# A change to a kernel

A Trainium2 kernel in Tile for eight cores. Each change is traced through the code before it is run; then its result is given, and at the end why.

## The inputs

From the reference program:

~~~python
kernel_name = 'mk_adj_ffn_d1_adj_r2_ac410e'
~~~

The reference program's inputs, by name, type and shape, before any split over the cores:

~~~text
x: bfloat16 [1354, 512]
adj: bfloat16 [1354, 1354]
L0_gnn_weight: bfloat16 [512, 512]
L0_gnn_bias: bfloat16 [512]
L0_ffn_norm_w: bfloat16 [512]
L0_ffn_w_macro: bfloat16 [4, 512]
L0_ffn_w_micro: bfloat16 [4, 2, 512]
L0_ffn_w1: bfloat16 [8, 1024, 512]
L0_ffn_w2: bfloat16 [8, 512, 1024]
~~~

## The kernel

This version passes the check below.

~~~python
import concourse.bass as bass
from concourse import mybir
BF = mybir.dt.bfloat16
F32 = mybir.dt.float32
ACT = mybir.ActivationFunctionType
OP = mybir.AluOpType
AX = mybir.AxisListType
ET = mybir.EngineType
G8 = [list(range(8))]
N, D, E, F = 1354, 512, 8, 1024
T, C = 85, 64
TP = 86
JT = [128] * 10 + [74]
EULER = 2.718281828459045
DA = 256
def input_shard_spec():
    return {}
def kernel(tc, ins, outs):
    nc = tc.nc
    PSUM = bass.MemoryType.PSUM
    with (
        tc.tile_pool(name="sb", bufs=1) as sb,
        tc.tile_pool(name="mm", bufs=4, space=PSUM) as pmm,
        tc.tile_pool(name="mp", bufs=2, space=PSUM) as pmp,
        tc.tile_pool(name="zt", bufs=2, space=PSUM) as pzt,
        tc.manual_schedule(engines={ET.PE, ET.DVE, ET.Activation, ET.Pool, ET.SP}),
    ):
        body(nc, tc, ins, outs, sb, pmm, pmp, pzt)
def body(nc, tc, ins, outs, sb, pmm, pmp, pzt):
    x, adj = ins["x"], ins["adj"]
    wg, bg = ins["L0_gnn_weight"], ins["L0_gnn_bias"]
    nw, wma, wmi = ins["L0_ffn_norm_w"], ins["L0_ffn_w_macro"], ins["L0_ffn_w_micro"]
    w1, w2 = ins["L0_ffn_w1"], ins["L0_ffn_w2"]
    out = outs[0]
    pe, dve, act, pool = nc.tensor, nc.vector, nc.scalar, nc.gpsimd
    def mm():
        return pmm.tile([128, 512], F32, name="mm", tag="mm")
    def tpt():
        return pmm.tile([128, 1024], BF, name="tpt", tag="mm")
    def mpt():
        return pmp.tile([128, 512], F32, name="mp", tag="mp")
    def ztt():
        return pzt.tile([128, 512], F32, name="zt", tag="zt")
    def mat(o, lhsT, rhs, start, stop):
        pe.matmul(o, lhsT=lhsT, rhs=rhs, start=start, stop=stop, skip_group_check=True)
    pact = act.partition_id()
    xa = sb.tile([128, 11, D], BF, name="xa")
    adjr = sb.tile([T, 2, N], BF, name="adjr")
    xo = sb.tile([T, 2, D], BF, name="xo")
    wgs = sb.tile([128, 4, D], BF, name="wgs")
    r13 = sb.tile([13, D], BF, name="r13")
    bgs = sb.tile([1, D], BF, name="bgs")
    w1n = sb.tile([128, 8, D], BF, name="w1n")
    w2n = sb.tile([128, 4, F], BF, name="w2n")
    def load_x(eng, a, b):
        eng.dma_start(out=xa[:, a:b, :], in_=x[a * 128 : b * 128, :].rearrange("(t p) d -> p t d", p=128))
    load_x(nc.sync, 0, 2)
    load_x(nc.sync, 2, 4)
    pw = nc.sync.snap(nc.sync.partition_id())
    load_x(nc.sync, 8, 10)
    nc.sync.dma_start(out=xa[:74, 10, :], in_=x[1280:1354, :])
    nc.sync.dma_start(out=wgs[:], in_=wg[:, :].rearrange("(k p) d -> p k d", p=128))
    nc.sync.dma_start(out=w1n[:], in_=w1[bass.ds(pw, 1), :, :].rearrange("o (t p) d -> p (o t) d", p=128))
    nc.sync.dma_start(out=w2n[:], in_=w2[bass.ds(pw, 1), :, :].rearrange("o (t p) f -> p (o t) f", p=128))
    rs_a = act.snap((pact * 1184) // 7)
    act.dma_start(out=adjr[:], in_=adj[bass.ds(rs_a, 170), :].rearrange("(p h) j -> p h j", h=2))
    load_x(act, 4, 6)
    load_x(act, 6, 8)
    act.dma_start(out=xo[:], in_=x[bass.ds(rs_a, 170), :].rearrange("(p h) d -> p h d", h=2))
    zero = sb.tile([128, D], BF, name="zero")
    dve.memset(zero[:], 0.0)
    ident = sb.tile([128, 128], BF, name="ident")
    pool.memset(ident[:], 0.0)
    pool.affine_select(out=ident[:], in_=ident[:], compare_op=OP.not_equal, fill=1.0, base=0,
                       pattern=[[-1, 128]], channel_multiplier=1)
    eps5 = sb.tile([128, 1], F32, name="eps5")
    pool.memset(eps5[:], 1e-5)
    pool.dma_start(out=r13[0:4, :], in_=wma[:, :])
    pool.dma_start(out=r13[4:12, :], in_=wmi[:, :, :].rearrange("g e d -> (g e) d"))
    pool.dma_start(out=r13[12:13, :], in_=nw[:].unsqueeze(0))
    pool.dma_start(out=bgs[:], in_=bg[:].unsqueeze(0))
    eps6 = sb.tile([128, 1], F32, name="eps6")
    pool.memset(eps6[:], 1e-6)
    ones = sb.tile([128, 170], BF, name="ones")
    pool.memset(ones[:], 1.0)
    omean = sb.tile([128, 128], BF, name="omean")
    pool.memset(omean[:], -1.0 / D)
    tri = sb.tile([T, T], BF, name="tri")
    pool.affine_select(out=tri[:], in_=ones[:T, :T], compare_op=OP.is_ge, fill=0.0, base=0,
                       pattern=[[1, T]], channel_multiplier=-1)
    iot = sb.tile([T, C], BF, name="iot")
    pool.iota(iot[:], pattern=[[1, C]], base=1, channel_multiplier=0, allow_small_or_imprecise_dtypes=True)
    tie = sb.tile([T, 4, 4], F32, name="tie")
    pool.memset(tie[:], 0.0)
    pool.affine_select(out=tie[:], in_=tie[:], compare_op=OP.is_gt, fill=1e-37, base=0,
                       pattern=[[1, 4], [-1, 4]], channel_multiplier=0)
    eul = sb.tile([T, 2, 8], F32, name="eul")
    pool.memset(eul[:], EULER)
    wx = [sb.tile([128, 4, 25], BF, name=f"wx{L}") for L in range(2)]
    pool.memset(wx[0][:, :, 12:13], -1.0 / D)
    pool.memset(wx[1][:, :, 12:13], 0.0)
    warm = sb.tile([128, 1], F32, name="warm")
    act.activation(warm[:], eps5[:], ACT.Sqrt)
    def pe_warm(n):
        w = ztt()
        for i in range(n):
            mat(w[:], zero[:, 0:128], zero[:], True, True)
    st = sb.tile([128, 11, 6], F32, name="st")
    mv = sb.tile([128, 11, 2], F32, name="mv")
    acc = sb.tile([128, 11, 2], F32, name="acc")
    junk = sb.tile([128, D], BF, name="junk")
    rst = sb.tile([128, 11], F32, name="rst")
    adjT = sb.tile([128, 11, 2, T], BF, name="adjT")
    adjS = sb.tile([128, 11, 2 * T], BF, name="adjS")
    def stats(j):
        P = JT[j]
        dve.bn_stats(st[:P, j, :], xa[:P, j, :])
        dve.bn_aggr(mv[:P, j, :], st[:P, j, :])
    def stats_act(j):
        P = JT[j]
        act.activation(junk[:P, :], xa[:P, j, :], ACT.Identity, accum_out=acc[:P, j, 0:1])
        act.activation(junk[:P, :], xa[:P, j, :], ACT.Square, accum_out=acc[:P, j, 1:2])
        pool.tensor_tensor(mv[:P, j, 0:1], acc[:P, j, 0:1], acc[:P, j, 0:1], OP.mult)
        pool.tensor_scalar(mv[:P, j, 0:1], mv[:P, j, 0:1], 1.0 / (D * D), None, OP.mult)
        pool.tensor_scalar(mv[:P, j, 1:2], acc[:P, j, 1:2], 1.0 / D, None, OP.mult)
        pool.tensor_tensor(mv[:P, j, 1:2], mv[:P, j, 1:2], mv[:P, j, 0:1], OP.subtract)
    def sqrt(j0, j1):
        P = JT[j0]
        act.activation(rst[:P, j0:j1], mv[:P, j0:j1, 1], ACT.Sqrt, bias=eps5[:P, :])
    def recip(j0, j1):
        P = JT[j0]
        dve.reciprocal(rst[:P, j0:j1], rst[:P, j0:j1])
    def scale(eng, *js):
        for j in js:
            P = JT[j]
            eng.tensor_scalar(adjS[:P, j, :], adjT[:P, j].rearrange("p h t -> p (h t)"), rst[:P, j : j + 1], None, OP.mult)
    def adj_tr(a, b):
        t = tpt()
        P = JT[a]
        for j in range(a, b):
            for h in range(2):
                o = ((j - a) * 2 + h) * TP
                pe.transpose(t[:P, o : o + T], adjr[:, h, j * 128 : j * 128 + P], ident[:T, :T])
        act.copy(adjT[:P, a:b].rearrange("p j h t -> p (j h) t"),
                 t[:P, 0 : (b - a) * 2 * TP].rearrange("p (j t) -> p j t", t=TP)[:, :, 0:T])
    ax = [mm(), mm()]
    def ax_mm(*js):
        for j in js:
            P = JT[j]
            for k in range(4):
                mat(ax[k // 2][:, (k % 2) * 170 : (k % 2) * 170 + 170], xa[:P, j, k * 128 : (k + 1) * 128],
                    adjS[:P, j], j == 0 and k % 2 == 0, j == 10)
    pe_warm(10)
    stats(0)
    stats(1)
    stats(2)
    stats_act(3)
    sqrt(0, 3)
    recip(0, 3)
    adj_tr(0, 4)
    sqrt(3, 4)
    scale(pool, 0, 1, 2)
    stats(4)
    recip(3, 4)
    scale(pool, 3)
    adj_tr(4, 8)
    stats(5)
    sqrt(4, 6)
    adj_tr(8, 10)
    adj_tr(10, 11)
    ax_mm(0, 1, 2, 3)
    stats(8)
    recip(4, 6)
    scale(pool, 4, 5)
    sqrt(8, 9)
    stats_act(9)
    stats(6)
    recip(8, 9)
    scale(pool, 8)
    ax_mm(4, 5, 8)
    wrT = sb.tile([128, 4, 13], F32, name="wrT")
    t = tpt()
    for k in range(4):
        pe.transpose(t[:, k * 14 : k * 14 + 13], r13[:, k * 128 : (k + 1) * 128], ident[:13, :13])
    wrf = sb.tile([128, 4, 12], F32, name="wrf")
    stats(7)
    sqrt(9, 10)
    sqrt(6, 8)
    dve.tensor_copy(wrT[:], t[:, 0:56].rearrange("p (k c) -> p k c", c=14)[:, :, 0:13])
    recip(9, 10)
    scale(pool, 9)
    stats(10)
    sqrt(10, 11)
    recip(6, 8)
    scale(dve, 6, 7)
    xtp = [ztt(), ztt()]
    for db in range(4):
        o = (db % 2) * 170
        mat(xtp[db // 2][:, o : o + 170], bgs[0:1, db * 128 : (db + 1) * 128], ones[0:1, 0:170], db % 2 == 0, False)
        for h in range(2):
            mat(xtp[db // 2][:, o + h * T : o + h * T + T], xo[:, h, db * 128 : (db + 1) * 128], ident[:T, :T], False, False)
    ax_mm(9, 6, 7)
    recip(10, 11)
    scale(dve, 10)
    ax_mm(10)
    pool.tensor_tensor(wrf[:], wrT[:, :, 0:12], wrT[:, :, 12:13].to_broadcast([128, 4, 12]), OP.mult)
    pool.tensor_copy(wx[1][:, :, 0:12], wrf[:])
    pool.tensor_tensor(wx[1][:, :, 13:25], wrf[:], wx[1][:, :, 0:12], OP.subtract)
    wcm = mm()
    for k in range(4):
        mat(wcm[0:1, :], omean[:, 0:1], wgs[:, k, :], k == 0, k == 3)
    wm = mm()
    for k in range(4):
        mat(wm[:, 0:25], omean[:], wx[1][:, k, :], k == 0, k == 3)
    axT = sb.tile([128, 4, 2 * T], BF, name="axT")
    act.copy(axT[:, 0:2, :].rearrange("p k t -> p (k t)"), ax[0][:, 0:340])
    dve.tensor_copy(axT[:, 2:4, :].rearrange("p k t -> p (k t)"), ax[1][:, 0:340])
    wcs = sb.tile([1, D], BF, name="wcs")
    act.copy(wcs[:], wcm[0:1, :])
    cm = mm()
    for k in range(4):
        mat(cm[0:1, 0:170], ones[:, 0:1], axT[:, k, :], k == 0, k == 3)
    wms = sb.tile([128, 25], F32, name="wms")
    wc = sb.tile([128, 4, 12], F32, name="wc")
    dve.tensor_copy(wms[:], wm[:, 0:25])
    cs = sb.tile([1, 2 * T], BF, name="cs")
    dve.tensor_copy(cs[:], cm[0:1, 0:170])
    pool.tensor_tensor(wms[:, 0:12], wms[:, 0:12], wms[:, 13:25], OP.add)
    pool.tensor_tensor(wc[:], wrf[:], wms[:, 0:12].unsqueeze(1).to_broadcast([128, 4, 12]), OP.add)
    pool.tensor_copy(wx[0][:, :, 0:12], wc[:])
    pool.tensor_tensor(wx[0][:, :, 13:25], wc[:], wx[0][:, :, 0:12], OP.subtract)
    for db in range(4):
        o = (db % 2) * 170
        for k in range(4):
            mat(xtp[db // 2][:, o : o + 170], wgs[:, k, db * 128 : (db + 1) * 128], axT[:, k, :], False, False)
        if db % 2:
            for d2 in (db - 1, db):
                o = (d2 % 2) * 170
                mat(xtp[db // 2][:, o : o + 170], wcs[0:1, d2 * 128 : (d2 + 1) * 128], cs[:], False, True)
    w1T = sb.tile([128, 4, F], BF, name="w1T")
    w2T = sb.tile([128, 8, D], BF, name="w2T")
    def w_tr(i, t):
        if i < 4:
            for f in range(8):
                pe.transpose(t[:, f * 128 : (f + 1) * 128], w1n[:, f, i * 128 : (i + 1) * 128], ident[:])
        else:
            f0 = 2 * (i - 4)
            for f in range(2):
                for k in range(4):
                    pe.transpose(t[:, f * 512 + k * 128 : f * 512 + (k + 1) * 128],
                                 w2n[:, k, (f0 + f) * 128 : (f0 + f + 1) * 128], ident[:])
    def w_out(i, t, eng):
        f0 = 2 * (i - 4)
        dst = w1T[:, i, :] if i < 4 else w2T[:, f0 : f0 + 2, :].rearrange("p f d -> p (f d)")
        if eng is act:
            act.copy(dst, t[:])
        else:
            eng.tensor_copy(dst, t[:])
    sel_st = [dict(), dict()]
    def evac_zT(L, zt):
        s = sel_st[L]
        s["zT"] = sb.tile([128, 4, 2 * T], BF, name=f"zT{L}")
        return s["zT"]
    def logits(L, lg, ks, first, last):
        zT = sel_st[L]["zT"]
        for h in range(2):
            for k in ks:
                mat(lg[:T, h * 32 : h * 32 + 25], zT[:, k, h * T : (h + 1) * T], wx[L][:, k, :],
                    first and h == 0 and k == ks[0], last and k == ks[-1])
    def select(L, lg, between, after):
        s = sel_st[L]
        ls = sb.tile([T, 2, 12], F32, name=f"ls{L}")
        df = sb.tile([T, 2, 4, 4], F32, name=f"df{L}")
        rank = sb.tile([T, 2, 4], F32, name=f"rank{L}")
        sel = sb.tile([T, 2, 4, 2], F32, name=f"sel{L}")
        mask = sb.tile([T, 2, 4, 2], BF, name=f"mask{L}")
        lgv = lg[:T, 0:64].rearrange("p (h c) -> p h c", h=2)
        lo = s["lo"] = sb.tile([T, 2, 13], F32, name=f"lo{L}")
        dve.tensor_copy(lo[:], lgv[:, :, 12:25])
        dve.tensor_tensor(ls[:], lgv[:, :, 0:12], lo[:, :, 1:13], OP.add)
        l = ls[:, :, 0:4]
        m = ls[:, :, 4:12].rearrange("p h (g e) -> p h g e", e=2)
        dve.tensor_tensor(df[:], l.unsqueeze(2).to_broadcast([T, 2, 4, 4]), l.unsqueeze(3).to_broadcast([T, 2, 4, 4]), OP.subtract)
        dve.tensor_tensor(sel[:, :, :, 0], m[:, :, :, 0], m[:, :, :, 1], OP.is_ge)
        dve.tensor_tensor(df[:], df[:], tie[:].unsqueeze(1).to_broadcast([T, 2, 4, 4]), OP.is_ge)
        dve.tensor_tensor(sel[:, :, :, 1], m[:, :, :, 0], m[:, :, :, 1], OP.is_lt)
        dve.tensor_reduce(rank[:], df[:], AX.X, OP.add)
        dve.scalar_tensor_tensor(mask[:], rank[:].unsqueeze(3).to_broadcast([T, 2, 4, 2]), 2.0, sel[:], OP.is_lt, OP.mult)
        mk = mask[:].rearrange("p h g e -> p h (g e)")
        between()
        cum = mm()
        mat(cum[:T, 0:8], tri[:], mk[:, 0, :], True, True)
        mat(cum[:T, 8:16], tri[:], mk[:, 1, :], True, False)
        mat(cum[:T, 8:16], ones[:T, :T], mk[:, 0, :], False, True)
        pos = sb.tile([T, 2, 8], BF, name=f"pos{L}")
        S = sb.tile([T, 2, 4, 8, 16], BF, name=f"S{L}")
        after()
        dve.tensor_tensor(pos[:], cum[:T, 0:16].rearrange("p (h e) -> p h e", h=2), mk, OP.mult)
        s.update(ls=ls, l=l, m=m, rank=rank, sel=sel, pos=pos, S=S)
    def onehot(L, h, eng=dve, s0=0, s1=4):
        s = sel_st[L]
        sh = [T, s1 - s0, 8, 16]
        eng.tensor_tensor(s["S"][:, h, s0:s1], s["pos"][:, h, :].unsqueeze(1).unsqueeze(3).to_broadcast(sh),
                          iot[:].rearrange("p (s c) -> p s c", c=16)[:, s0:s1].unsqueeze(2).to_broadcast(sh), OP.is_equal)
    def dispatch(L, zn, during):
        s = sel_st[L]
        S = s["S"]
        cp = [mm() for k in range(4)]
        comp = [sb.tile([128, 8, 2, 4, 16], BF, name=f"comp{L}{i}") for i in range(2)]
        recv = [sb.tile([128, 8, 2, C], BF, name=f"recv{L}{i}") for i in range(2)]
        with tc.collective(replica_groups=G8, shared_outs=[recv[0][:], recv[1][:]], sems=2) as cc:
            for k in range(4):
                mat(cp[k][:], zn[0][:, k * 128 : (k + 1) * 128], S[:, 0].rearrange("p s e c -> p (s e c)"), True, False)
            for k in range(4):
                mat(cp[k][:], zn[1][:, k * 128 : (k + 1) * 128], S[:, 1].rearrange("p s e c -> p (s e c)"), False, True)
            n = [0, 0]
            for i in range(2):
                for kk in range(2):
                    k = 2 * i + kk
                    src = cp[k][:].rearrange("p (s e c) -> p e s c", s=4, e=8)
                    nws = wrT[:, k, 12:13]
                    if kk:
                        dve.tensor_scalar(comp[i][:, :, kk], src, nws, None, OP.mult)
                    else:
                        act.activation(comp[i][:, :, kk], src, ACT.Identity, scale=nws)
                n[i] = cc.remote_dma_broadcast_einops(recv[i][:].rearrange("p r k c -> p r (k c)"),
                                                      comp[i][:].rearrange("p e k s c -> p e (k s c)"),
                                                      remote_sem=cc.sems[i], rearrange="R p S f -> S p R f")
            for i in range(2):
                cc.wait_inc(cc.sems[i], n[i], acquire=[recv[i][:]])
            during()
        return recv
    def weights(L, r):
        s = sel_st[L]
        l, m, rank, sel, S = s["l"], s["m"], s["rank"], s["sel"], s["S"]
        mx = sb.tile([T, 2], F32, name=f"mx{L}")
        ex = sb.tile([T, 2, 4], F32, name=f"ex{L}")
        sm = sb.tile([T, 2], F32, name=f"sm{L}")
        um = sb.tile([T, 2, 4], F32, name=f"um{L}")
        ue = sb.tile([T, 2, 4, 2], F32, name=f"ue{L}")
        cw = sb.tile([T, 2, 8], F32, name=f"cw{L}")
        ud = sb.tile([T, 2, 4], F32, name=f"ud{L}")
        rb = lambda n: r.unsqueeze(2).to_broadcast([T, 2, n])
        dve.tensor_reduce(mx[:], l, AX.X, OP.max)
        dve.tensor_reduce(um[:], m, AX.X, OP.max)
        dve.tensor_tensor(ex[:], l, mx[:].unsqueeze(2).to_broadcast([T, 2, 4]), OP.subtract)
        dve.tensor_tensor(ue[:], m, um[:].unsqueeze(3).to_broadcast([T, 2, 4, 2]), OP.subtract)
        dve.tensor_tensor(ex[:], ex[:], rb(4), OP.mult)
        dve.tensor_tensor(ue[:], ue[:], r.unsqueeze(2).unsqueeze(3).to_broadcast([T, 2, 4, 2]), OP.mult)
        pool.tensor_tensor(ex[:], eul[:, :, 0:4], ex[:], OP.pow)
        pool.tensor_tensor(ue[:].rearrange("p h g e -> p h (g e)"), eul[:], ue[:].rearrange("p h g e -> p h (g e)"), OP.pow)
        dve.tensor_reduce(sm[:], ex[:], AX.X, OP.add)
        dve.reciprocal(sm[:], sm[:])
        dve.tensor_tensor(ex[:], ex[:], sm[:].unsqueeze(2).to_broadcast([T, 2, 4]), OP.mult)
        dve.scalar_tensor_tensor(ex[:], rank[:], 2.0, ex[:], OP.is_lt, OP.mult)
        dve.tensor_reduce(sm[:], ex[:], AX.X, OP.add)
        dve.tensor_scalar(sm[:], sm[:], 1e-9, None, OP.add)
        dve.reciprocal(sm[:], sm[:])
        dve.tensor_tensor(ex[:], ex[:], sm[:].unsqueeze(2).to_broadcast([T, 2, 4]), OP.mult)
        dve.tensor_reduce(um[:], ue[:], AX.X, OP.add)
        dve.reciprocal(um[:], um[:])
        dve.tensor_scalar(ud[:], um[:], 1e-9, None, OP.add)
        dve.reciprocal(ud[:], ud[:])
        dve.tensor_tensor(um[:], um[:], ud[:], OP.mult)
        dve.tensor_tensor(ex[:], ex[:], um[:], OP.mult)
        dve.tensor_tensor(cw[:].rearrange("p h (g e) -> p h g e", e=2), ex[:].unsqueeze(3).to_broadcast([T, 2, 4, 2]), sel[:], OP.mult)
        Sw = sb.tile([T, 2, 4, 8, 16], BF, name=f"Sw{L}")
        for h in range(2):
            dve.tensor_tensor(Sw[:, h], S[:, h], cw[:, h, :].unsqueeze(1).unsqueeze(3).to_broadcast([T, 4, 8, 16]), OP.mult)
        s["Sw"] = Sw
    def make_P(L):
        s = sel_st[L]
        Pm = sb.tile([128, 4, 2, T], BF, name=f"Pm{L}")
        t = tpt()
        for ss in range(4):
            for h in range(2):
                o = (ss * 2 + h) * TP
                pe.transpose(t[:, o : o + T], s["Sw"][:, h, ss].rearrange("p e c -> p (e c)"), ident[:T, :T])
        dve.tensor_copy(Pm[:].rearrange("p s h t -> p (s h) t"), t[:, 0 : 8 * TP].rearrange("p (j t) -> p j t", t=TP)[:, :, 0:T])
        s["Pm"] = Pm
    def mlp_h(L, recv, mid):
        hT = sb.tile([128, 8, 4, 8, 16], BF, name=f"hT{L}")
        NB = 4
        def half(f, i, hp):
            for kk in range(2):
                k = 2 * i + kk
                mat(hp[:], w1T[:, k, f * 128 : (f + 1) * 128], recv[i][:, :, kk, :], k == 0, k == 3)
        def evac(f, hp):
            act.activation(hT[:, f].rearrange("p s r c -> p r s c"), hp[:].rearrange("p (r s c) -> p r s c", r=8, s=4), ACT.Silu)
        hps = [mm() for f in range(NB)]
        for f in range(NB):
            half(f, 0, hps[f])
        for f in range(NB):
            half(f, 1, hps[f])
            evac(f, hps[f])
        for f in range(NB, 8):
            hp = mm()
            half(f, 0, hp)
            half(f, 1, hp)
            evac(f, hp)
            if f == 6:
                mid()
        return hT
    def mlp_y(L, hT):
        yr = [sb.tile([128, 4, w], BF, name=f"yr{L}{i}") for i, w in enumerate((DA, D - DA))]
        ys = [sb.tile([128, 4, w], BF, name=f"ys{L}{i}") for i, w in enumerate((DA, D - DA))]
        with tc.collective(replica_groups=G8, shared_outs=[yr[0][:], yr[1][:]], sems=2) as cc:
            n = [0, 0]
            for i, (c0, c1) in enumerate(((0, DA), (DA, D))):
                for s in range(4):
                    yp = mm()
                    for f in range(8):
                        mat(yp[:, 0 : c1 - c0], hT[:, f, s].rearrange("p r c -> p (r c)"), w2T[:, f, c0:c1], f == 0, f == 7)
                    if s % 2:
                        dve.tensor_copy(ys[i][:, s, :], yp[:, 0 : c1 - c0])
                    else:
                        act.copy(ys[i][:, s, :], yp[:, 0 : c1 - c0])
                n[i] = cc.remote_dma_broadcast_einops(yr[i][:], ys[i][:], remote_sem=cc.sems[i], rearrange="R (S c) s d -> S (R c) s d")
            for i in range(2):
                cc.wait_inc(cc.sems[i], n[i], acquire=[yr[i][:]])
        return yr
    zT = evac_zT(0, xtp)
    act.copy(zT[:, 0:2, :].rearrange("p k t -> p (k t)"), xtp[0][:, 0:340])
    act.copy(zT[:, 2, :], xtp[1][:, 0:170])
    dve.tensor_copy(zT[:, 3, :], xtp[1][:, 170:340])
    x1p = pmp.tile([128, 1024], BF, name="x1p", tag="mp")
    lg = mm()
    for k in (0, 1, 2, 3):
        if k == 3:
            logits(0, lg, range(4), True, True)
        for h in range(2):
            pe.transpose(x1p[:T, h * D + k * 128 : h * D + (k + 1) * 128], zT[:, k, h * T : (h + 1) * T], ident[:])
    wt = [tpt(), pzt.tile([128, 1024], BF, name="wt1", tag="zt"), pzt.tile([128, 1024], BF, name="wt2", tag="zt"),
          pmp.tile([128, 1024], BF, name="wt3", tag="mp")]
    x1s = sb.tile([T, 2, D], BF, name="x1s")
    ss = sb.tile([T, 2], F32, name="ss0")
    m2 = sb.tile([T, 2], F32, name="m20")
    rq = sb.tile([T, 2, 2], F32, name="rq")
    nmr = sb.tile([T, 2, 2], F32, name="nmr")
    for h in range(2):
        act.activation(junk[:T, :], x1p[:T, h * D : (h + 1) * D], ACT.Square, accum_out=ss[:, h : h + 1])
    act.copy(x1s[:].rearrange("p h d -> p (h d)"), x1p[:T, :])
    def between0():
        w_tr(0, wt[0])
        w_out(0, wt[0], act)
    def after0():
        nm = sel_st[0]["lo"][:, :, 0]
        dve.tensor_tensor(m2[:], nm, nm, OP.mult)
        dve.scalar_tensor_tensor(ss[:], ss[:], 1.0 / D, m2[:], OP.mult, OP.subtract)
        dve.tensor_scalar(rq[:, 0, :], ss[:], 1e-5, None, OP.add)
        dve.scalar_tensor_tensor(rq[:, 1, :], rq[:, 0, :], 1e-6, ss[:], OP.mult, OP.add)
        act.activation(rq[:], rq[:], ACT.Sqrt)
        for i in range(1, 4):
            w_tr(i, wt[i])
    select(0, lg, between0, after0)
    dve.reciprocal(rq[:], rq[:])
    dve.tensor_tensor(nmr[:], rq[:], sel_st[0]["lo"][:, :, 0].unsqueeze(1).to_broadcast([T, 2, 2]), OP.mult)
    onehot(0, 0)
    onehot(0, 1)
    rs1, rr = rq[:, 0, :], rq[:, 1, :]
    zn = [sb.tile([T, D], BF, name=f"zn0{h}") for h in range(2)]
    act.activation(zn[0][:], x1s[:, 0, :], ACT.Identity, bias=nmr[:, 1, 0:1], scale=rr[:, 0:1])
    dve.tensor_scalar(zn[1][:], x1s[:, 1, :], rr[:, 1:2], nmr[:, 1, 1:2], OP.mult, OP.add)
    w_out(1, wt[1], act)
    w_out(2, wt[2], dve)
    w_out(3, wt[3], dve)
    zh = sb.tile([T, 2, D], BF, name="zh")
    mp, ztp = [], []
    def during0():
        for i in range(4, 8):
            t = pzt.tile([128, 1024], BF, name=f"wt{i}", tag="zt")
            w_tr(i, t)
            w_out(i, t, dve if i % 2 == 0 else act)
        act.activation(zh[:, 0, :], x1s[:, 0, :], ACT.Identity, bias=nmr[:, 0, 0:1], scale=rs1[:, 0:1])
        dve.tensor_scalar(zh[:, 1, :], x1s[:, 1, :], rs1[:, 1:2], nmr[:, 0, 1:2], OP.mult, OP.add)
        mp.extend([mpt(), mpt()])
        ztp.extend([ztt(), ztt()])
        for h in range(2):
            mat(mp[h][:T, :], ident[:T, :T], zh[:, h, :], True, False)
        for db in range(4):
            for h in range(2):
                o = (db % 2) * 170 + h * T
                mat(ztp[db // 2][:, o : o + T], zh[:, h, db * 128 : (db + 1) * 128], ident[:T, :T], db % 2 == 0 and h == 0, False)
    recv = dispatch(0, zn, during0)
    weights(0, rr)
    hT = mlp_h(0, recv, lambda: make_P(0))
    act.activation(warm[:], eps5[:], ACT.Sqrt)
    yr = mlp_y(0, hT)
    Pm = sel_st[0]["Pm"]
    zT = evac_zT(1, ztp)
    ss1 = sb.tile([T, 2, 2], F32, name="ss1")
    lg = mm()
    r1 = sb.tile([T, 2], F32, name="r1")
    def mixT(i):
        for db in (0, 1) if i == 0 else (2, 3):
            o = (db % 2) * 170
            for s in range(4):
                mat(ztp[db // 2][:, o : o + 170], yr[i][:, s, (db % 2) * 128 : (db % 2 + 1) * 128],
                    Pm[:, s].rearrange("p h t -> p (h t)"), False, s == 3)
    def mix(i, h):
        c0, c1 = ((0, DA), (DA, D))[i]
        for s in range(4):
            mat(mp[h][:T, c0:c1], Pm[:, s, h, :], yr[i][:, s, :], False, s == 3)
        act.activation(junk[:T, c0:c1], mp[h][:T, c0:c1], ACT.Square, accum_out=ss1[:, h, i : i + 1])
    mixT(0)
    act.copy(zT[:, 0:2, :].rearrange("p k t -> p (k t)"), ztp[0][:, 0:340])
    mix(0, 0)
    mix(0, 1)
    logits(1, lg, range(0, 2), True, False)
    mixT(1)
    act.copy(zT[:, 2, :], ztp[1][:, 0:170])
    dve.tensor_copy(zT[:, 3, :], ztp[1][:, 170:340])
    mix(1, 0)
    logits(1, lg, range(2, 4), False, True)
    mix(1, 1)
    zn = [sb.tile([T, D], BF, name=f"zn1{h}") for h in range(2)]
    def between1():
        pe_warm(4)
        dve.tensor_reduce(r1[:], ss1[:], AX.X, OP.add)
        act.activation(r1[:], r1[:], ACT.Sqrt, scale=1.0 / D, bias=eps6[:T, :])
    def after1():
        dve.reciprocal(r1[:], r1[:])
        for h in range(2):
            act.activation(zn[h][:], mp[h][:T, :], ACT.Identity, scale=r1[:, h : h + 1])
    select(1, lg, between1, after1)
    onehot(1, 0)
    onehot(1, 1)
    pe_warm(5)
    xz = sb.tile([T, 2, D], F32, name="xz")
    def during1():
        act.activation(warm[:], eps5[:], ACT.Silu)
        pe_warm(8)
        for h in range(2):
            dve.tensor_tensor(xz[:, h, :], mp[h][:T, :], x1s[:, h, :], OP.add)
    recv = dispatch(1, zn, during1)
    weights(1, r1[:])
    hT = mlp_h(1, recv, lambda: make_P(1))
    yr = mlp_y(1, hT)
    Pm = sel_st[1]["Pm"]
    dst = out[0:1183, :].rearrange("(b t) d -> b t d", b=7)
    for i, (c0, c1) in enumerate(((0, DA), (DA, D))):
        w = c1 - c0
        ob = sb.tile([T, 2, w], BF, name=f"ob{i}")
        og = sb.tile([T, 8, 2, w], BF, name=f"og{i}")
        with tc.collective(replica_groups=G8, shared_outs=[og[:]], sems=1) as cc:
            for h in range(2):
                mo = mpt()
                for s in range(4):
                    mat(mo[:T, 0:w], Pm[:, s, h, :], yr[i][:, s, :], s == 0, s == 3)
                dve.tensor_tensor(ob[:, h, :], mo[:T, 0:w], xz[:, h, c0:c1], OP.add)
            n = cc.remote_dma_broadcast_einops(og[:], ob[:], remote_sem=cc.sems[0], repeat="R p h d -> S p R h d")
            cc.wait_inc(cc.sems[0], n, acquire=[og[:]])
        for h in range(2):
            (nc.sync if h == 0 else act).dma_start(out=dst[:, 0:168, c0:c1].rearrange("b (p h) d -> h p b d", h=2)[h], in_=og[0:84, 0:7, h, :])
        nc.sync.dma_start(out=out[1184:1354, c0:c1].rearrange("(p h) d -> p h d", h=2), in_=og[:, 7])
        act.dma_start(out=dst[:, 168:169, c0:c1].rearrange("b t d -> t b d"), in_=og[84:85, 0:7, 0, :])
        nc.sync.dma_start(out=out[1183:1184, c0:c1], in_=og[84:85, 6, 1, :])
~~~

## The check

Each version is built for the chip and then run in the instruction-level simulator with its race detector on. The run must end, and the outputs must be finite and agree with the reference within bounds. A version can fail by a data race, a semaphore race, a deadlock, NaN or inf, wrong values, a read of memory that it has not written, or a refusal by the build. The simulator fills memory that was never written with NaN and refuses most reads of bytes that still belong to an earlier tile. Tile gives a tile its slot at its first write; tiles of one tag take their slots in the order in which the code first writes them, while other ready work may be reordered; a deadlock over slots is found when the kernel is built.

## Change 1, to the kernel above

~~~diff
--- before.py
+++ after.py
@@ -58,15 +58,16 @@
     load_x(nc.sync, 2, 4)
     pw = nc.sync.snap(nc.sync.partition_id())
     load_x(nc.sync, 8, 10)
+    load_x(nc.sync, 6, 8)
     nc.sync.dma_start(out=xa[:74, 10, :], in_=x[1280:1354, :])
+    rs_s = nc.sync.snap((pw * 1184) // 7)
+    nc.sync.dma_start(out=xo[:], in_=x[bass.ds(rs_s, 170), :].rearrange("(p h) d -> p h d", h=2))
     nc.sync.dma_start(out=wgs[:], in_=wg[:, :].rearrange("(k p) d -> p k d", p=128))
     nc.sync.dma_start(out=w1n[:], in_=w1[bass.ds(pw, 1), :, :].rearrange("o (t p) d -> p (o t) d", p=128))
     nc.sync.dma_start(out=w2n[:], in_=w2[bass.ds(pw, 1), :, :].rearrange("o (t p) f -> p (o t) f", p=128))
     rs_a = act.snap((pact * 1184) // 7)
     act.dma_start(out=adjr[:], in_=adj[bass.ds(rs_a, 170), :].rearrange("(p h) j -> p h j", h=2))
     load_x(act, 4, 6)
-    load_x(act, 6, 8)
-    act.dma_start(out=xo[:], in_=x[bass.ds(rs_a, 170), :].rearrange("(p h) d -> p h d", h=2))
     zero = sb.tile([128, D], BF, name="zero")
     dve.memset(zero[:], 0.0)
     ident = sb.tile([128, 128], BF, name="ident")
@@ -101,6 +102,9 @@
     pool.memset(wx[1][:, :, 12:13], 0.0)
     warm = sb.tile([128, 1], F32, name="warm")
     act.activation(warm[:], eps5[:], ACT.Sqrt)
+    def pe_warm_on(w, n):
+        for i in range(n):
+            mat(w[:, 64:512], zero[:, 0:128], zero[:, 64:512], False, True)
     def pe_warm(n):
         w = ztt()
         for i in range(n):
@@ -110,7 +114,6 @@
     acc = sb.tile([128, 11, 2], F32, name="acc")
     junk = sb.tile([128, D], BF, name="junk")
     rst = sb.tile([128, 11], F32, name="rst")
-    adjT = sb.tile([128, 11, 2, T], BF, name="adjT")
     adjS = sb.tile([128, 11, 2 * T], BF, name="adjS")
     def stats(j):
         P = JT[j]
@@ -118,31 +121,36 @@
         dve.bn_aggr(mv[:P, j, :], st[:P, j, :])
     def stats_act(j):
         P = JT[j]
-        act.activation(junk[:P, :], xa[:P, j, :], ACT.Identity, accum_out=acc[:P, j, 0:1])
-        act.activation(junk[:P, :], xa[:P, j, :], ACT.Square, accum_out=acc[:P, j, 1:2])
-        pool.tensor_tensor(mv[:P, j, 0:1], acc[:P, j, 0:1], acc[:P, j, 0:1], OP.mult)
-        pool.tensor_scalar(mv[:P, j, 0:1], mv[:P, j, 0:1], 1.0 / (D * D), None, OP.mult)
-        pool.tensor_scalar(mv[:P, j, 1:2], acc[:P, j, 1:2], 1.0 / D, None, OP.mult)
-        pool.tensor_tensor(mv[:P, j, 1:2], mv[:P, j, 1:2], mv[:P, j, 0:1], OP.subtract)
+        act.activation(junk[:P, :], xa[:P, j, :], ACT.Identity, scale=1.0 / D, accum_out=acc[:P, j, 0:1])
+        act.activation(junk[:P, :], xa[:P, j, :], ACT.Square, scale=D ** -0.5, accum_out=acc[:P, j, 1:2])
+    def var_dve(j):
+        P = JT[j]
+        dve.tensor_tensor(acc[:P, j, 0:1], acc[:P, j, 0:1], acc[:P, j, 0:1], OP.mult)
+        dve.tensor_tensor(mv[:P, j, 1:2], acc[:P, j, 1:2], acc[:P, j, 0:1], OP.subtract)
     def sqrt(j0, j1):
         P = JT[j0]
         act.activation(rst[:P, j0:j1], mv[:P, j0:j1, 1], ACT.Sqrt, bias=eps5[:P, :])
     def recip(j0, j1):
         P = JT[j0]
         dve.reciprocal(rst[:P, j0:j1], rst[:P, j0:j1])
-    def scale(eng, *js):
+    adj_bank = {}
+    def adj_tr(t, a, b):
+        for j in range(a, b):
+            P = JT[j]
+            for h in range(2):
+                o = ((j - a) * 2 + h) * TP
+                adj_bank[j] = t, o - h * TP
+                pe.transpose(t[:P, o : o + T], adjr[:, h, j * 128 : j * 128 + P], ident[:T, :T])
+    def evac(eng, *js):
         for j in js:
             P = JT[j]
-            eng.tensor_scalar(adjS[:P, j, :], adjT[:P, j].rearrange("p h t -> p (h t)"), rst[:P, j : j + 1], None, OP.mult)
-    def adj_tr(a, b):
-        t = tpt()
-        P = JT[a]
-        for j in range(a, b):
-            for h in range(2):
-                o = ((j - a) * 2 + h) * TP
-                pe.transpose(t[:P, o : o + T], adjr[:, h, j * 128 : j * 128 + P], ident[:T, :T])
-        act.copy(adjT[:P, a:b].rearrange("p j h t -> p (j h) t"),
-                 t[:P, 0 : (b - a) * 2 * TP].rearrange("p (j t) -> p j t", t=TP)[:, :, 0:T])
+            t, o = adj_bank[j]
+            src = t[:P, o : o + 2 * TP].rearrange("p (h t) -> p h t", t=TP)[:, :, 0:T]
+            dst = adjS[:P, j, :].rearrange("p (h t) -> p h t", h=2)
+            if eng is act:
+                act.activation(dst, src, ACT.Identity, scale=rst[:P, j : j + 1])
+            else:
+                dve.tensor_scalar(dst, src, rst[:P, j : j + 1], None, OP.mult)
     ax = [mm(), mm()]
     def ax_mm(*js):
         for j in js:
@@ -156,62 +164,57 @@
     stats(2)
     stats_act(3)
     sqrt(0, 3)
+    var_dve(3)
     recip(0, 3)
-    adj_tr(0, 4)
-    sqrt(3, 4)
-    scale(pool, 0, 1, 2)
+    adj_tr(pmp.tile([128, 1024], BF, name="at0", tag="mp"), 0, 5)
+    adj_tr(pmp.tile([128, 1024], BF, name="at1", tag="mp"), 5, 10)
+    adj_tr(tpt(), 10, 11)
+    evac(act, 0, 1, 2)
     stats(4)
-    recip(3, 4)
-    scale(pool, 3)
-    adj_tr(4, 8)
     stats(5)
-    sqrt(4, 6)
-    adj_tr(8, 10)
-    adj_tr(10, 11)
-    ax_mm(0, 1, 2, 3)
+    stats_act(9)
+    sqrt(3, 6)
+    ax_mm(0, 1, 2)
+    pe_warm(3)
     stats(8)
-    recip(4, 6)
-    scale(pool, 4, 5)
-    sqrt(8, 9)
-    stats_act(9)
+    recip(3, 6)
+    evac(act, 3, 4, 5)
     stats(6)
-    recip(8, 9)
-    scale(pool, 8)
-    ax_mm(4, 5, 8)
+    var_dve(9)
+    sqrt(8, 10)
+    sqrt(6, 7)
+    stats_act(7)
+    ax_mm(3, 4, 5)
+    stats(10)
+    recip(8, 10)
+    recip(6, 7)
+    evac(dve, 8, 9, 6)
+    sqrt(10, 11)
     wrT = sb.tile([128, 4, 13], F32, name="wrT")
+    wrf = sb.tile([128, 4, 12], F32, name="wrf")
     t = tpt()
     for k in range(4):
         pe.transpose(t[:, k * 14 : k * 14 + 13], r13[:, k * 128 : (k + 1) * 128], ident[:13, :13])
-    wrf = sb.tile([128, 4, 12], F32, name="wrf")
-    stats(7)
-    sqrt(9, 10)
-    sqrt(6, 8)
-    dve.tensor_copy(wrT[:], t[:, 0:56].rearrange("p (k c) -> p k c", c=14)[:, :, 0:13])
-    recip(9, 10)
-    scale(pool, 9)
-    stats(10)
-    sqrt(10, 11)
-    recip(6, 8)
-    scale(dve, 6, 7)
     xtp = [ztt(), ztt()]
     for db in range(4):
         o = (db % 2) * 170
         mat(xtp[db // 2][:, o : o + 170], bgs[0:1, db * 128 : (db + 1) * 128], ones[0:1, 0:170], db % 2 == 0, False)
         for h in range(2):
             mat(xtp[db // 2][:, o + h * T : o + h * T + T], xo[:, h, db * 128 : (db + 1) * 128], ident[:T, :T], False, False)
-    ax_mm(9, 6, 7)
+    wcm = pmp.tile([128, 512], F32, name="wcm", tag="mp")
+    for k in range(4):
+        mat(wcm[0:1, :], omean[:, 0:1], wgs[:, k, :], k == 0, k == 3)
+    ax_mm(8, 9, 6)
     recip(10, 11)
-    scale(dve, 10)
-    ax_mm(10)
+    var_dve(7)
+    sqrt(7, 8)
+    recip(7, 8)
+    evac(act, 10, 7)
+    dve.tensor_copy(wrT[:], t[:, 0:56].rearrange("p (k c) -> p k c", c=14)[:, :, 0:13])
+    ax_mm(7, 10)
     pool.tensor_tensor(wrf[:], wrT[:, :, 0:12], wrT[:, :, 12:13].to_broadcast([128, 4, 12]), OP.mult)
     pool.tensor_copy(wx[1][:, :, 0:12], wrf[:])
     pool.tensor_tensor(wx[1][:, :, 13:25], wrf[:], wx[1][:, :, 0:12], OP.subtract)
-    wcm = mm()
-    for k in range(4):
-        mat(wcm[0:1, :], omean[:, 0:1], wgs[:, k, :], k == 0, k == 3)
-    wm = mm()
-    for k in range(4):
-        mat(wm[:, 0:25], omean[:], wx[1][:, k, :], k == 0, k == 3)
     axT = sb.tile([128, 4, 2 * T], BF, name="axT")
     act.copy(axT[:, 0:2, :].rearrange("p k t -> p (k t)"), ax[0][:, 0:340])
     dve.tensor_copy(axT[:, 2:4, :].rearrange("p k t -> p (k t)"), ax[1][:, 0:340])
@@ -220,19 +223,23 @@
     cm = mm()
     for k in range(4):
         mat(cm[0:1, 0:170], ones[:, 0:1], axT[:, k, :], k == 0, k == 3)
+    cs = sb.tile([1, 2 * T], BF, name="cs")
+    dve.tensor_copy(cs[:], cm[0:1, 0:170])
+    wm = mm()
     wms = sb.tile([128, 25], F32, name="wms")
     wc = sb.tile([128, 4, 12], F32, name="wc")
-    dve.tensor_copy(wms[:], wm[:, 0:25])
-    cs = sb.tile([1, 2 * T], BF, name="cs")
-    dve.tensor_copy(cs[:], cm[0:1, 0:170])
-    pool.tensor_tensor(wms[:, 0:12], wms[:, 0:12], wms[:, 13:25], OP.add)
-    pool.tensor_tensor(wc[:], wrf[:], wms[:, 0:12].unsqueeze(1).to_broadcast([128, 4, 12]), OP.add)
-    pool.tensor_copy(wx[0][:, :, 0:12], wc[:])
-    pool.tensor_tensor(wx[0][:, :, 13:25], wc[:], wx[0][:, :, 0:12], OP.subtract)
     for db in range(4):
         o = (db % 2) * 170
         for k in range(4):
             mat(xtp[db // 2][:, o : o + 170], wgs[:, k, db * 128 : (db + 1) * 128], axT[:, k, :], False, False)
+        if db == 0:
+            for k in range(4):
+                mat(wm[:, 0:25], omean[:], wx[1][:, k, :], k == 0, k == 3)
+            dve.tensor_copy(wms[:], wm[:, 0:25])
+            pool.tensor_tensor(wms[:, 0:12], wms[:, 0:12], wms[:, 13:25], OP.add)
+            pool.tensor_tensor(wc[:], wrf[:], wms[:, 0:12].unsqueeze(1).to_broadcast([128, 4, 12]), OP.add)
+            pool.tensor_copy(wx[0][:, :, 0:12], wc[:])
+            pool.tensor_tensor(wx[0][:, :, 13:25], wc[:], wx[0][:, :, 0:12], OP.subtract)
         if db % 2:
             for d2 in (db - 1, db):
                 o = (d2 % 2) * 170
@@ -430,7 +437,7 @@
             logits(0, lg, range(4), True, True)
         for h in range(2):
             pe.transpose(x1p[:T, h * D + k * 128 : h * D + (k + 1) * 128], zT[:, k, h * T : (h + 1) * T], ident[:])
-    wt = [tpt(), pzt.tile([128, 1024], BF, name="wt1", tag="zt"), pzt.tile([128, 1024], BF, name="wt2", tag="zt"),
+    wt = [None, pzt.tile([128, 1024], BF, name="wt1", tag="zt"), pzt.tile([128, 1024], BF, name="wt2", tag="zt"),
           pmp.tile([128, 1024], BF, name="wt3", tag="mp")]
     x1s = sb.tile([T, 2, D], BF, name="x1s")
     ss = sb.tile([T, 2], F32, name="ss0")
@@ -439,10 +446,8 @@
     nmr = sb.tile([T, 2, 2], F32, name="nmr")
     for h in range(2):
         act.activation(junk[:T, :], x1p[:T, h * D : (h + 1) * D], ACT.Square, accum_out=ss[:, h : h + 1])
-    act.copy(x1s[:].rearrange("p h d -> p (h d)"), x1p[:T, :])
     def between0():
-        w_tr(0, wt[0])
-        w_out(0, wt[0], act)
+        pass
     def after0():
         nm = sel_st[0]["lo"][:, :, 0]
         dve.tensor_tensor(m2[:], nm, nm, OP.mult)
@@ -453,25 +458,29 @@
         for i in range(1, 4):
             w_tr(i, wt[i])
     select(0, lg, between0, after0)
+    onehot(0, 0)
     dve.reciprocal(rq[:], rq[:])
     dve.tensor_tensor(nmr[:], rq[:], sel_st[0]["lo"][:, :, 0].unsqueeze(1).to_broadcast([T, 2, 2]), OP.mult)
-    onehot(0, 0)
     onehot(0, 1)
     rs1, rr = rq[:, 0, :], rq[:, 1, :]
     zn = [sb.tile([T, D], BF, name=f"zn0{h}") for h in range(2)]
-    act.activation(zn[0][:], x1s[:, 0, :], ACT.Identity, bias=nmr[:, 1, 0:1], scale=rr[:, 0:1])
-    dve.tensor_scalar(zn[1][:], x1s[:, 1, :], rr[:, 1:2], nmr[:, 1, 1:2], OP.mult, OP.add)
+    for h in range(2):
+        act.activation(zn[h][:], x1p[:T, h * D : (h + 1) * D], ACT.Identity, bias=nmr[:, 1, h : h + 1], scale=rr[:, h : h + 1])
     w_out(1, wt[1], act)
     w_out(2, wt[2], dve)
-    w_out(3, wt[3], dve)
     zh = sb.tile([T, 2, D], BF, name="zh")
     mp, ztp = [], []
     def during0():
-        for i in range(4, 8):
-            t = pzt.tile([128, 1024], BF, name=f"wt{i}", tag="zt")
+        act.activation(warm[:], eps5[:], ACT.Silu)
+        w_out(3, wt[3], dve)
+        for i, pl, tg in ((0, pmm, "mm"), (4, pmm, "mm"), (5, pzt, "zt"), (6, pzt, "zt"), (7, pmm, "mm")):
+            t = pl.tile([128, 1024], BF, name=f"wt{i}", tag=tg)
             w_tr(i, t)
-            w_out(i, t, dve if i % 2 == 0 else act)
-        act.activation(zh[:, 0, :], x1s[:, 0, :], ACT.Identity, bias=nmr[:, 0, 0:1], scale=rs1[:, 0:1])
+            w_out(i, t, act if i in (0, 6) else dve)
+        act.copy(x1s[:].rearrange("p h d -> p (h d)"), x1p[:T, :])
+    def mid0():
+        make_P(0)
+        dve.tensor_scalar(zh[:, 0, :], x1s[:, 0, :], rs1[:, 0:1], nmr[:, 0, 0:1], OP.mult, OP.add)
         dve.tensor_scalar(zh[:, 1, :], x1s[:, 1, :], rs1[:, 1:2], nmr[:, 0, 1:2], OP.mult, OP.add)
         mp.extend([mpt(), mpt()])
         ztp.extend([ztt(), ztt()])
@@ -483,7 +492,7 @@
                 mat(ztp[db // 2][:, o : o + T], zh[:, h, db * 128 : (db + 1) * 128], ident[:T, :T], db % 2 == 0 and h == 0, False)
     recv = dispatch(0, zn, during0)
     weights(0, rr)
-    hT = mlp_h(0, recv, lambda: make_P(0))
+    hT = mlp_h(0, recv, mid0)
     act.activation(warm[:], eps5[:], ACT.Sqrt)
     yr = mlp_y(0, hT)
     Pm = sel_st[0]["Pm"]
~~~

### Trace

1. The diff, hunk by hunk.
 - Loads: `load_x(…, 6, 8)` and the `xo` load move from ACT to SP, with a new `rs_s`.
 - `pe_warm_on` is added.
 - `adjT` is removed. `stats_act` now produces scaled sums, and `var_dve` replaces the Pool arithmetic.
 - `adj_tr` takes a tile and `evac` replaces `scale`, reading PSUM directly. Tags are mp (`at0`, `at1`) and mm (the tile for j=10).
 - The statistics and `ax_mm` sequence is rewritten. `wcm` moves to tag mp, and `pe_warm(3)` uses zt.
 - `wm` moves inside the `db == 0` trip.
 - Layer 0: `wt[0]` is dropped from `between0`, and `zn` is read from `x1p`. The `x1s` copy, `w_out(3)` and transposes 0 and 4 to 7 sit in `during0`, with tags mm and zt.
 - `mid0` does `make_P(0)`, `zh`, and the first matmuls into `mp` and `ztp`.

2. Loads. SP loads x tiles 0-1, 2-3, 8-9, 6-7 and 10; ACT loads 4-5. All 11 are covered once. `rs_s = nc.sync.snap((pw * 1184) // 7)` uses `pw`, snapped on the same engine. Core 7 gives 1184, and 1184 + 170 = 1354 = N, so the slice ends at the last row. Core 1 gives 169, the same row as `rs_a`. `xo` and `adjr` therefore cover the same rows.

3. Statistics. Is the variance still right? Identity with `scale=1.0 / D` accumulates the mean. Square with `scale=D ** -0.5` accumulates sum(x²)/D. `var_dve` squares the mean in place and writes `mv[:P, j, 1:2]`, the only column that `sqrt` reads. `mv[:, j, 0]` stays unwritten for j = 3, 9, 7, and nothing reads it. `pe_warm_on` is never called.

4. Does each `sqrt` follow its producers?
 - `sqrt(0,3)`: stats 0-2.
 - `sqrt(3,6)`: `var_dve(3)`, stats 4 and 5.
 - `sqrt(8,10)`: stats 8 and `var_dve(9)`.
 - `sqrt(6,7)`: stats 6.
 - `sqrt(10,11)`: stats 10, with P = 74.
 - `sqrt(7,8)`: `var_dve(7)`.
 Each reciprocal follows its square root, and each `evac` its reciprocal: (0-2), (3-5), (8, 9, 6) and (10, 7). No column of `rst` is used before it is written.

5. Is there a cycle between ACT and DVE, both kept in program order?
 - DVE's `var_dve(3)` needs ACT's `stats_act(3)`, which precedes `sqrt(0,3)`; that square root needs only earlier DVE stats.
 - `recip(3,6)` needs `sqrt(3,6)`, ahead of which stand `evac(act, 0, 1, 2)` and `stats_act(9)`. Those need `recip(0,3)` and PE transposes, all earlier.
 - `var_dve(7)` needs `stats_act(7)`, then ACT's `sqrt(7,8)`, then DVE's `recip(7,8)`, then ACT's `evac(act, 10, 7)`.
 Every edge points backwards in the text, so no cycle arises here.

6. Bank layout. `at0` is [128, 1024] BF, 2048 bytes, one bank. The last tile in it has local index 4, o = 688, ending at 860 ≤ 1024. In `adj_bank[j] = t, o - h * TP`, h = 0 stores o, and h = 1 stores (o + 86) - 86, the same. `evac` reads 172 columns as two of 86 and keeps 85 of each, so the pad column is not read. Starts are multiples of 172 bytes, 4-byte aligned. The Trainium skill's PSUM page says a 2-byte transpose with an odd count zeroes the following half-word; that is the pad column. For j = 10, P = 74 and the read is `t[:74, 0:172]` with pads excluded, matching what was written.

7. Operands of `evac`. ACT and DVE may read bf16 from PSUM, each has only one PSUM tensor input, and the scale is an fp32 [P, 1] in SBUF. The output is SBUF. The old code had Pool scale an SBUF copy; no Pool instruction now touches PSUM. ACT evacuates j = 5 and 7 while DVE evacuates 8, 9 and 6 from the same bank `at1`. Could two readers collide? The tool serializes a same-bank pair of two engines within a tensor, so those reads are ordered.

8. `ax_mm` order is 0,1,2 / 3,4,5 / 8,9,6 / 7,10: eleven distinct tiles. The start flag comes only at j = 0 and k even, so once per bank; the second half finds clear bits and overwrites. Stop is at j = 10, which is still last. The sum is complete.

9. mp slots (2). `at0` and `at1` fill both. `wcm` needs `at0` released, after `evac` of j = 4 on ACT, well before `wcm` in the text. `x1p` needs `at1` released: ACT's `evac` of 7, also earlier. `wt3` needs `wcm` read by `act.copy(wcs[:], …)`, earlier. `mp[0]` and `mp[1]` then need `x1p` and `wt3`, whose last reads (`act.copy(x1s…)` and `w_out(3, …)`) are in `during0`, before `mid0`. This closes.

10. zt slots (2). Two warm tiles have no readers; then `xtp` takes both, freed by the zT copies. `wt1` and `wt2` follow, then `wt5` and `wt6` after `w_out(1)` and `w_out(2)`, then `ztp` after the copies of 5 and 6. All releases precede.

11. mm slots (4), in first-write order: the j=10 tile, `ax[0]`, `ax[1]`, the wrT tile. `cm` needs one back: the j=10 tile is free after `evac(act, 10, 7)`, the wrT tile after its DVE copy. `wm` takes the other. Then `lg` and `cum` take slots freed by `ax` or `cm`. `cp` takes four after `lo`/`ls` and `pos` have read. In `during0`, `wt0`, `wt4` and `wt7` need three `cp` tiles, read by the `comp` instructions before. The four `hps` tiles need the remaining `cp` and those three, whose `w_out` calls are earlier. In `mid0` `make_P` adds one mm tile at f = 6, as before. Is any holder waiting on PE work behind the blocked instruction? Each release is an ACT or DVE read of already issued PE output, so no.

12. Small weights. `wrT` is copied by DVE before Pool's `wrf`; `wx[1]` is finished before `wm` is issued at `db == 0`; `wms`, `wc` and `wx[0]` come before `logits(0)`. The `wm` group uses another bank than `xtp`, so its first_mm cannot clear the open `xtp` sums.

13. Layer 0. `zn[h]` on ACT uses `rr[:, h:h+1]` and `nmr[:, 1, h:h+1]`, the old coefficients on the same data before its copy to `x1s`. `onehot(0, 0)` moved ahead needs only `pos`. `x1s` is written in `during0`; its first reader is `zh` in `mid0`, then `xz`. `w1T` slabs 1-3 and slab 0 are all written before `mlp_h`; `w2T` before `mlp_y`.

14. `mid0` runs once at f == 6, so `mp` and `ztp` are extended once before `evac_zT(1, ztp)`. Their start flags are unchanged: `mp` starts over all 512 columns, `ztp` starts once per bank. Later `mix` and `mixT` accumulate on set bits. `make_P` needs `Sw`, from `weights(0, rr)` before. Values are unchanged.

15. Collective side: the semaphores, counts and `acquire` lists are untouched; `during0` still runs after the waits are written. Which engine waits is not printed, but the work moved there feeds neither the `comp` data nor the broadcast. SBUF shrinks by `adjT`, 3740 bytes per partition.

16. Weighing: no fault is found. The riskiest new access is the direct read of `at1` by ACT and DVE followed by `x1p` taking that slot. It closes on `evac(act, 10, 7)` being written before `x1p` and on bank-level serialization. A small doubt remains over the builder's treatment of the `rs_s` bounds. The forecast is a pass.

Verdict before the run: it passes the check (chance of passing: 87 in 100).

### Result

The version passed the check.

## Why change 1 passed

A near version read memory that it had not written, or went out of bounds:

~~~text
concourse.bass_interp.WorkerFailure: Worker process crashed during simulation: 1 (exit code 1), 2 (exit code 1), 3 (exit code 1), 4 (exit code 1), 5 (exit code 1), 6 (exit code 1), 7 (exit code 1), 8 (exit code 1)
Worker 1 raised RuntimeError: Attempt to read data for psum tensor mm_391 (id: 15) accessed memory that's potentially conflicting with
- mm_173 (line 37, id: 1)
(The other workers' errors are in this exception's `raised`, and on stderr.)
~~~

From that version to this one:

~~~diff
--- before.py
+++ after.py
@@ -448,5 +448,5 @@
         act.activation(junk[:T, :], x1p[:T, h * D : (h + 1) * D], ACT.Square, accum_out=ss[:, h : h + 1])
     def between0():
-        pe_warm_on(lg, 2)
+        pass
     def after0():
         nm = sel_st[0]["lo"][:, :, 0]
~~~

The near version differs in one line: `between0` ran `pe_warm_on(lg, 2)` where this one has `pass`.

That helper's matmuls write `w[:, 64:512]` on all 128 partitions with start `False`. The logits before them write only `lg[:T, …]`, with T = 85. The Trainium skill's PSUM page states the deciding rule: a starting matmul clears written-bits over the whole bank, but only in the quadrants it writes. For 85 rows that is partitions 0 to 95. On partitions 96 to 127 the bits survive from the slot's earlier tile, so the matmul adds to that tile's data, which is a read.

The message agrees: reading `mm_391` touched bytes of `mm_173`. These are likely `lg` and one of the `ax` tiles. `ax` covers 128 partitions and columns 0 to 339, so columns 64 to 339 overlap; `wm` stops at column 24, and `cm` has one row.

Here `pass` keeps every write to `lg` within `[:T]` and columns 0 to 56. The second token group lands on bits cleared by the first, and `lgv` reads only written columns. The wider accumulations hold too: `xtp`, `ztp` and `ax` each start with a matmul over 128 partitions.

On a chip the near version would add zeros to cells that `select` does not read (not run).

The trace in hindsight. The forecast was right. Step 3's remark that `pe_warm_on` is "never called" closes the place where the near version failed, but it does not ask what the helper would do to a bank started over only 85 rows. Step 8 applies the clear-bit rule to `ax` without the quadrant limit; it holds there because `ax` starts on 128 partitions. Step 15 left open which engine waits: `wait_inc` by default holds none, and later accesses to the acquired buffers wait. The pass also settles the doubt about `rs_s` in step 16 for the build and the simulator.

To carry over. When warm-up matmuls without a start flag are put on a live PSUM tile, compare their partitions and columns with the quadrants that the tile's starting matmul cleared; outside those, they accumulate on an earlier tile's data wherever its written-bits are still set.
